# A change to a kernel

A Trainium2 kernel in raw Bass. Each change is traced through the code before it is run; then its result is given, and at the end why.

## The inputs

The reference program's inputs, by name, type and shape:

~~~text
x: float32 [6250, 128]
src: int32 [100000]
dst: int32 [100000]
edge_attr_64: float32 [100000, 64]
edge_type_64: int32 [100000]
edge_weight: float32 [100000]
node_vec: float32 [6250]
L0_gnn_W_node: float32 [128, 128]
L0_gnn_b_node: float32 [128]
L0_gnn_W_edge: float32 [64, 128]
L0_gnn_b_edge: float32 [128]
L0_gnn_lyr_We: float32 [2, 128, 128]
L0_gnn_lyr_be: float32 [2, 128]
L0_gnn_lyr_W: float32 [2, 128, 128]
L0_gnn_att_src: float32 [2, 128]
L0_gnn_att_dst: float32 [2, 128]
L0_gnn_lyr_bias: float32 [2, 128]
L1_gnn_W: float32 [128, 128]
L1_gnn_b: float32 [128]
L2_gnn_rel_table: float32 [64, 128]
L2_gnn_Wq: float32 [128, 128]
L2_gnn_bq: float32 [128]
L2_gnn_Wk: float32 [128, 128]
L2_gnn_bk: float32 [128]
L2_gnn_Wv: float32 [128, 128]
L2_gnn_bv: float32 [128]
L2_gnn_W1: float32 [257, 128]
L2_gnn_b1: float32 [128]
L2_gnn_W2: float32 [128, 1]
L2_gnn_b2: float32 [1]
L2_gnn_time_coeff: float32 []
L3_gnn_W_in: float32 [128, 128]
L3_gnn_b_in: float32 [128]
L3_gnn_W_msg: float32 [128, 128]
L3_gnn_W_ih: float32 [384, 128]
L3_gnn_b_ih: float32 [384]
L3_gnn_W_hh: float32 [384, 128]
L3_gnn_b_hh: float32 [384]
L3_gnn_W_out: float32 [128, 128]
L3_gnn_b_out: float32 [128]
~~~

## The kernel

This version passes the check below. Parts that the changes do not touch are left out, as marked.

~~~python
from contextlib import ExitStack, contextmanager
import numpy as np
import concourse.bass as bass
from concourse import mybir
F32 = mybir.dt.float32
I32 = mybir.dt.int32
BF16 = mybir.dt.bfloat16
ALU = mybir.AluOpType
ACT = mybir.ActivationFunctionType
AX = mybir.AxisListType.X
P = 128
N = 6250
E = 100000
D = 128
BLOCKS = -(-N // P)
QUADS = -(-BLOCKS // 4)
NBP = QUADS * 4
NPAD = NBP * P
GT = 4
GE = GT * P
GROUPS = -(-E // GE)
HALF_G = GROUPS // 2
TILES = GROUPS * GT
V = GROUPS + BLOCKS - 1
VC = -(-V // P)
VP = VC * P
FULL = E // GE
REST = E - FULL * GE
PAD = GE - REST
NO_NODE = 8191
BIG = float(2.0 ** 100)
RING = 4
SLOTS = 14
KEEP = 7
WSLOTS = 16
WCOLS = D + 3
EARLY = 5
KEPT_FIRST = 12
KEPT_PREP = 36
KEPT = ((KEPT_PREP, 115, 126), (0, 76, 86))
SLOPE = 0.2
EPS = 1e-5
HEADS = 8
HD = D // HEADS
SCALE = float(HD) ** -0.5
TYPES = 64
TP = 112
TC = TILES // TP
VT = TILES + BLOCKS - 1
ITERS = VT // GT
# ... lines 51 to 57 stand in the diff
        self.sem, self.n = sem, 0
    def inc(self, ins, by=1):
        ins.then_inc(self.sem, by)
        self.n += by
        return self.n
def build(nc, A, out):
    top = ExitStack()
    with top:
        def sb(stack, name, shape, dt=F32):
            return stack.enter_context(nc.sbuf_tensor(name, shape, dt))
        def ps(stack, name, shape, dt=F32):
            return stack.enter_context(nc.psum_tensor(name, shape, dt))
        used = []
        def sem(stack, name):
            s = stack.enter_context(nc.semaphore(name))
            used.append(s)
            return s
        @contextmanager
        def phase():
            with ExitStack() as st:
                used.clear()
                yield st
                with nc.Block() as block:
                    @block.gpsimd
                    def _(pool):
                        for s in used:
                            pool.sem_clear(s)
        ident = sb(top, "ident", [P, P])
        iota = sb(top, "iota", [P, P])
        x_n = sb(top, "x_n", [P, NBP * D])
        acc = sb(top, "acc", [P, NBP * D + 8])
        tmp = sb(top, "tmp", [P, WSLOTS * GT * WCOLS])
        dst_tab = sb(top, "dst_tab", [P, VP * GT])
        w_tab = sb(top, "w_tab", [P, VP * GT])
        blk_row = sb(top, "blk_row", [1, VP], I32)
        grp_row = sb(top, "grp_row", [1, VP], I32)
        src_g = sb(top, "src_g", [P, TILES], I32)
        dst_g = tmp[:, WSLOTS * GT * WCOLS - TILES:WSLOTS * GT * WCOLS].bitcast(I32)
        w_g = sb(top, "w_g", [P, TILES])
        slot_row = sb(top, "slot_row", [1, VP], I32)
        done_row = sb(top, "done_row", [1, GROUPS], I32)
        drel_v = sb(top, "drel_v", [P, VT])
        src_v = sb(top, "src_v", [P, VT], I32)
        tm_v = sb(top, "tm_v", [P, VT])
        blkv_row = sb(top, "blkv_row", [1, VT], I32)
        bank_row = sb(top, "bank_row", [1, VT], I32)
        ends_row = sb(top, "ends_row", [1, P], I32)
        pid = sb(top, "vt_pid", [P, 3])
        deg = sb(top, "deg", [P, NBP])
        edge_rows = nc.dram_tensor("edge_rows", (GROUPS, 4 * GE), I32).ap()
        dst_flat = nc.dram_tensor("dst_flat", (GROUPS * GE + 2,), I32).ap()
        dflat_v = nc.dram_tensor("dflat_v", (VT * P + 2,), I32).ap()
        cut_v = nc.dram_tensor("cut_v", (VT * P + 1,), BF16).ap()
        drel_rows = nc.dram_tensor("drel_rows", (VT, P), BF16).ap()
        typev_rows = nc.dram_tensor("typev_rows", (VT, P), BF16).ap()
        oh_dram = nc.dram_tensor("oh_dram", (ITERS * P, 2 * GE), BF16).ap()
        lo_rows = nc.dram_tensor("lo_rows", (GROUPS, 2 * GE), BF16).ap()
        edge_v = nc.dram_tensor("edge_v", (ITERS * P, GE), F32).ap()
        gat_tab = nc.dram_tensor("gat_tab", (NPAD, D), F32).ap()
        gcn_tab = nc.dram_tensor("gcn_tab", (NPAD, D), F32).ap()
        rel_tab = nc.dram_tensor("rel_tab", (NPAD, 2 * D), F32).ap()
        ggn_tab = nc.dram_tensor("ggn_tab", (NPAD, D), F32).ap()
        def row(ap):
            return ap.rearrange("(o f) -> o f", o=1)
        def load(n, shape, src_ap):
            t = sb(top, "w_" + n, shape)
            loads.append((t, src_ap))
            return t
        def col(ap):
            return ap.rearrange("(p o) -> p o", o=1)
        def rep(ap):
            return ap.partition_broadcast(P)
        loads = []
        w_node = load("node", [P, D], A["L0_gnn_W_node"])
        b_node = load("b_node", [P, 1], col(A["L0_gnn_b_node"]))
        w_lyr = load("lyr", [P, 2, D], A["L0_gnn_lyr_W"].rearrange("l k f -> k l f"))
        att = load("att", [P, 2, 2], None)
        b_lyr1 = load("b_lyr1", [P, D], rep(A["L0_gnn_lyr_bias"][1, :]))
        w_gcn = load("gcn", [P, D], A["L1_gnn_W"])
        b_gcn = load("b_gcn", [P, D], rep(A["L1_gnn_b"]))
# ... lines 138 to 195 left out
        before = sb(top, "vt_before", [TP, TC], I32)
# ... lines 197 to 227 left out
        with phase() as st:
# ... lines 229 to 248 left out
            ps_last = ps(st, "ps_last", [P, GROUPS])
            ps_blk = ps(st, "ps_blk", [1, VP])
            ps_grp = ps(st, "ps_grp", [1, VP])
            ps_slot = ps(st, "ps_slot", [1, VP])
            slotv = sb(st, "slotv", [P, VC])
            mult = sb(st, "mult", [P, GROUPS // SLOTS])
            ps_tr = ps(st, "ps_tr", [P, 2, GE])
# ... lines 256 to 275 left out
            with nc.Block() as block:
# ... lines 277 to 328 left out
                def _(pool):
                    g = nc.gpsimd
                    g.iota(giota[:, :], pattern=[[HALF_G, 2]], base=0, channel_multiplier=1).then_inc(s_cp, 1)
                    g.iota(viota[:, :], pattern=[[P, VC]], base=0, channel_multiplier=1).then_inc(s_cp, 1)
                    g.iota(iota_i[:, :], pattern=[[1, P]], base=0, channel_multiplier=0).then_inc(s_cp, 1)
# ... lines 334 to 352 left out
                def _(dve):
# ... lines 354 to 369 left out
                    link(v.tensor_copy(iota[:, :], iota_i[:, :]))
# ... lines 371 to 382 left out
                    link(v.tensor_scalar(mult[:, :], iota[:, 0:M], float(SLOTS), None, ALU.mult))
# ... lines 384 to 424 left out
                def _(pe):
                    pe.wait_ge(s_cp, 5)
                    pe.wait_ge(s_last, 1)
                    for c in range(2):
                        i = nc.tensor.matmul(ps_last[:, c * HALF_G:(c + 1) * HALF_G],
                                             last[:, c:c + 1].to_broadcast([HALF_G, P]), ident[0:HALF_G, 0:HALF_G],
# ... lines 431 to 458 left out
        hi_g = sb(gat, "hi_g", [P, 2, TILES])
        wslot_row = sb(gat, "wslot_row", [1, VT], I32)
        COLS = 3
        gx = sb(gat, "gx", [P, COLS, TILES])
        zx = sb(gat, "zx", [P, NBP * COLS])
# ... lines 464 to 467 left out
        with phase() as st:
            s_x = sem(st, "x_in")
            hi_i = tmp[:, TC * VT:TC * VT + 2 * TILES].bitcast(I32).rearrange("p (a t) -> p a t", a=2)
# ... lines 471 to 505 left out
            ps_t = [ps(st, f"ps_wt{i}", [P, 512]) for i in range(2)]
            ps_v = [ps(st, f"vt_psv{i}", [P, 2, 512]) for i in range(2)]
            ps_r = [ps(st, f"vt_psr{i}", [P, 512]) for i in range(2)]
# ... lines 509 to 535 left out
            with nc.Block() as block:
                @block.sync
                def _(sp):
# ... lines 539 to 548 left out
                    for i in range(3):
                        sp.dma_start(bkp[i:i + 1, :].rearrange("o (t d) -> o t d", d=D), bk_piece[0:1, i, :].unsqueeze(1).to_broadcast([1, GT, D])).then_inc(s_bkp, 16)
# ... lines 551 to 559 left out
                def _(pool):
                    g = nc.gpsimd
                    g.iota(tcol_i[:, :], pattern=[[1, TC]], base=0, channel_multiplier=TC).then_inc(s_io, 1)
                    g.iota(viota_i, pattern=[[1, VT]], base=0, channel_multiplier=0).then_inc(s_io, 1)
                    g.iota(vch_i[:, :], pattern=[[VR, RC]], base=0, channel_multiplier=1).then_inc(s_io, 1)
                    g.iota(pid_i[:, :], pattern=[[0, 2]], base=0, channel_multiplier=1).then_inc(s_io, 1)
                    keep_gathers(pool, A["x"], KEPT_FIRST, KEPT_PREP - KEPT_FIRST, k_land, k_st)
                @block.tensor
                def _(pe):
# ... lines 569 to 587 left out
                    mm(ps_t[(NT + 1) % 2][:, 0:2], b_node[:, 0:1].to_broadcast([P, P]), att_w[:, 0, :], start=True, stop=True).then_inc(s_wt, 1)
# ... lines 589 to 595 left out
                    mm(ps_t[(NT + 1) % 2][:, 0:D + 2], b_col[:, 0:1].to_broadcast([P, P]), w_gat1[:, :], start=True, stop=True).then_inc(s_wt, 1)
# ... lines 597 to 601 left out
                    mm(ps_t[NT % 2][:, 0:D], b_in[:, 0:1].to_broadcast([P, P]), w_msg[:, :], start=True, stop=True).then_inc(s_wt, 1)
                    pe.wait_ge(s_ids, 1)
                    pe.wait_ge(s_OH, TC)
                    table(0, lambda t: ids_t[:, t, 2 * P:2 * P + 1].to_broadcast([TP, P]))
# ... lines 606 to 670 left out
                def _(dve):
# ... lines 672 to 683 left out
                    v.tensor_copy(ids_t[:, :, 2 * P:2 * P + 1], tcol_i[:, :].unsqueeze(2))
# ... lines 685 to 733 left out
                    v.tensor_scalar(bank_row[:, :], blkv_row[:, :], BANKS - 1, None, ALU.bitwise_and)
# ... lines 735 to 753 left out
                    wide_b = bch[:, :].unsqueeze(2).to_broadcast([VR, RC, P])
# ... lines 755 to 764 left out
                    v.tensor_scalar(scol[:, :].unsqueeze(2), sd[:, :, 0:1], c_sd[:, 0:1], None, ALU.add)
                    v.tensor_scalar(dcol[:, :].unsqueeze(2), sd[:, :, 1:2], c_sd[:, 1:2], None, ALU.add)
                    dve.wait_ge(s_er2, 1)
                    link(v.tensor_copy(ends_row[:, :], ps_r[0][0:1, 0:P]))
        def quad(t, q, width=D):
            return t[:, bass.ds(q * (4 * width), 4 * width)]
        def table_rows(tab, q):
            return tab[bass.ds(q * (4 * P), 4 * P), :].rearrange("(j p) c -> p j c", p=P)
        def wide(ap, n):
            return ap.unsqueeze(2).to_broadcast([P, ap.shape[1], n])
        def gat_between():
            with phase() as st:
# ... lines 777 to 780 left out
                ps_a = [ps(st, f"n_psa{i}", [P, 4 * P]) for i in range(2)]
                ps_c = [ps(st, f"n_psc{i}", [P, 4, 256]) for i in range(2)]
# ... lines 783 to 789 left out
                with nc.Block() as block:
# ... lines 791 to 808 left out
                    def _(dve):
                        v = nc.vector
                        for q in range(QUADS + 2):
# ... lines 812 to 820 left out
                            if q >= 2:
# ... lines 822 to 825 left out
                                v.tensor_tensor(gsb[:, n % 2, :, :], ps_c[n % 2][:, :, 0:D], c_two[:, 0:D].unsqueeze(1).to_broadcast([P, 4, D]), ALU.add)
                                v.tensor_scalar(scol[:, n * 4:n * 4 + 4].unsqueeze(2), ps_c[n % 2][:, :, D:D + 1], c_two[:, D:D + 1], None, ALU.add)
                                v.tensor_scalar(dcol[:, n * 4:n * 4 + 4].unsqueeze(2), ps_c[n % 2][:, :, D + 1:D + 2], c_two[:, D + 1:D + 2], None,
# ... lines 829 to 871 left out
        def group_of(eng, v):
            return eng.value_load(grp_row[0:1, bass.ds(v, 1)], min_val=0, max_val=GROUPS - 1)
        def slot_of(eng, v):
            return eng.value_load(slot_row[0:1, bass.ds(v, 1)], min_val=0, max_val=SLOTS - 1)
        def landed(name, slots=SLOTS):
            return [top.enter_context(nc.semaphore(f"{name}_landed{k}")) for k in range(slots)]
# ... lines 878 to 886 left out
        def gat_logits(l):
            with phase() as st:
# ... lines 889 to 891 left out
                oh = sb(st, f"g{l}_oh", [P, RING, 2 * GE], BF16)
# ... lines 893 to 898 left out
                u = tmp[:, 0:TILES]
                ps_c = [ps(st, f"g{l}_psc{i}", [P, 2 * GT, 64]) for i in range(2)]
# ... lines 901 to 917 left out
                with nc.Block() as block:
                    @block.gpsimd
                    def _(pool):
                        nc.gpsimd.iota(pid_i[:, :], pattern=[[0, 1]], base=0, channel_multiplier=1).then_inc(s_pid, 1)
# ... lines 922 to 926 left out
                    def _(act):
# ... lines 928 to 931 left out
                        def digits(g, k):
                            act.dma_start(trow[:, k % RING, :], lo_rows[bass.ds(g, 1), :].to_broadcast([P, 2 * GE])).then_inc(s_lo[k % RING], 16)
                        def onehot(i, k, more):
# ... lines 935 to 939 left out
                            nc.scalar.activation(oh[:, k, GE:2 * GE], sq[:, k % 2, :], ACT.Relu, scale=-1.0, bias=1.0).then_inc(s_oh2, 1)
# ... lines 941 to 955 left out
                    def _(dve):
                        v = nc.vector
                        def onehot(g, k, r):
                            dve.wait_ge(s_lo[k % RING], r * 16 + 16)
                            dve.wait_ge(s_c, g + 1)
                            v.tensor_scalar(oh[:, k % RING, 0:GE], trow[:, k % RING, 0:GE], pid[:, :], None, ALU.is_equal).then_inc(s_oh, 1)
                        def match(g, k):
                            hi = hi_g[:, :, bass.ds(g * GT, GT)].unsqueeze(3).to_broadcast([P, 2, GT, NBP])
                            dve.wait_ge(s_pick, g + 1)
                            v.tensor_tensor(eq[:, k % 2, :, :, :], iota[:, 0:NBP].unsqueeze(1).unsqueeze(1).to_broadcast([P, 2, GT, NBP]), hi,
# ... lines 966 to 974 left out
                        def add(g, k):
                            dve.wait_ge(s_pick, g + 3)
                            v.tensor_tensor(u[:, bass.ds(g * GT, GT)], pick[:, k % 2, 0, :], pick[:, k % 2, 1, :], ALU.add).then_inc(s_u, 1)
# ... lines 978 to 1017 left out
                        v.tensor_copy(gx[:, 2, :], w_g[:, :]).then_inc(s_u, 1)
                        v.scalar_tensor_tensor(gx[:, 0, :], u[:, :], SLOPE, u[:, :], ALU.mult, ALU.max).then_inc(s_u, 1)
                        dve.wait_ge(s_u, GROUPS + 2)
                    @block.tensor
                    def _(pe):
                        pe.sem_inc(s_c, RING)
                        pe.wait_ge(s_part, 10)
                        for i in range(0, GROUPS // RING):
                            for k in range(RING):
# ... lines 1027 to 1030 left out
                                for a in range(2):
                                    for t in range(GT):
                                        for n in range(3):
                                            m = nc.tensor.matmul(ps_c[k % 2][:, a * GT + t, 0:NBP], oh[:, k, a * GE + t * P:a * GE + (t + 1) * P],
                                                                 part[:, a, n, :], start=(n == 0), stop=(n == 2))
                                m.then_inc(s_c, 1)
        def segment_softmax(name, x, heads, last_max=None, aside=None, kept=None):
            tiles, flat = TILES, dst_flat
# ... lines 1039 to 1042 left out
            with phase() as st:
# ... lines 1044 to 1056 left out
                ps_x = [ps(st, f"{name}_psx{i}", [P, 512]) for i in range(2)]
                ps_e = ps(st, name + "_pse", [1, 2, P])
                ps_s = ps(st, name + "_pss", [P, 1])
# ... lines 1060 to 1188 left out
        def rel_softmax():
# ... lines 1190 to 1194 left out
            with phase() as st:
# ... lines 1196 to 1206 left out
                ps_x = [ps(st, f"rel_sm_psx{i}", [P, 512]) for i in range(2)]
                ps_e = ps(st, "rel_sm_pse", [1, 4, P])
                ps_s = ps(st, "rel_sm_pss", [P, 2])
# ... lines 1210 to 1280 left out
                        link(v.memset(first[:, :, :], 0.0))
                        v.memset(f3[:, 0, :, 0:1], LOW)
                        v.memset(f3[:, 1, :, CH - 1:CH], LOW)
                        v.memset(give[:, :, :], LOW)
                        dve.wait_ge(s_cut, 16 * 2 * HEADS)
                        dve.wait_ge(s_xc, len(parts))
                        scan(one, xs, 0, LOW).then_inc(s_c, 1)
                        scan(two, xs, 1, LOW).then_inc(s_c, 1)
                        c.n += 2
                        dve.wait_ge(s_c, c.n)
                        dve.wait_ge(s_in, 1)
                        v.tensor_tensor(ends[:, 1:2], inner[:, :], cut[:, 0:1], ALU.min)
                        v.tensor_tensor(ends[:, 3:4], inner[:, :], cut[:, W:W + 1], ALU.min)
                        v.tensor_copy(ends[:, 0:1], one[:, W - 1:W])
                        v.tensor_copy(ends[:, 2:3], two[:, 0:1]).then_inc(s_t, 1)
                        dve.wait_ge(s_e, 1)
                        link(v.tensor_copy(rows_[:, :, :], ps_e[:, :, :]))
                        r4 = rows_[:, :, :].rearrange("o (w i) r -> o w i r", i=2)
                        link(v.tensor_tensor(r4[:, :, 1, :], r4[:, :, 1, :], first[:, :, :], ALU.add))
                        v.tensor_tensor_scan(first[:, 0, :], rows_[:, 1, :], rows_[:, 0, :], LOW, ALU.add, ALU.max)
                        link(v.tensor_tensor_scan(first[:, 1, ::-1], rows_[:, 3, ::-1], rows_[:, 2, ::-1], LOW, ALU.add, ALU.max))
                        g3 = give[:, :, :].rearrange("o w (h c) -> o w h c", c=CH)
                        v.tensor_copy(g3[:, 0, :, 1:CH], f3[:, 0, :, 0:CH - 1])
                        v.tensor_copy(g3[:, 1, :, 0:CH - 1], f3[:, 1, :, 1:CH]).then_inc(s_g, 1)
                        dve.wait_ge(s_s, 1)
                        link(v.tensor_copy(start[:, :], ps_s[:, :]))
                        link(scan(two, xs, 0, start[:, 0:1]))
                        link(scan(one, two, 1, start[:, 1:2]))
                        for j, m in parts:
                            piece = slice(j * P, (j + m) * P)
                            v.tensor_tensor(xs[:, piece], xs[:, piece], one[:, piece], ALU.subtract).then_inc(s_m, 1)
        def gat_sums(l):
            es = sb(gat, f"f{l}_self", [P, NBP])
            has = sb(gat, f"f{l}_has", [P, NBP])
            me = sb(gat, f"f{l}_max", [P, NBP])
            mm_ = sb(gat, f"f{l}_all_max", [P, NBP])
            z = sb(gat, f"f{l}_z", [P, NBP])
            def finish(dve, act, s_ch, s_e):
                z3 = zx[:, :].rearrange("p (b c) -> p b c", c=COLS)
                def flat(c):
                    return z3[:, :, c:c + 1].rearrange("p b o -> p (b o)")
                if dve is None:
                    for t in (of_sum, of_self):
                        act.wait_ge(s_ch, F_EXP)
                        nc.scalar.activation(t[:, :], t[:, :], ACT.Exp).then_inc(s_e, 1)
                    return
                v = nc.vector
                c = Count(s_ch)
                def link(ins):
                    dve.wait_ge(s_ch, c.inc(ins))
                link(v.tensor_tensor(z[:, :], scol[:, :], dcol[:, :], ALU.add))
                link(v.scalar_tensor_tensor(es[:, :], z[:, :], SLOPE, z[:, :], ALU.mult, ALU.max))
                link(v.tensor_scalar(has[:, :], flat(0), 0.0, None, ALU.is_gt))
                if l == 0:
                    v.tensor_copy(has_in[:, :], has[:, :])
                link(v.tensor_scalar(me[:, :], has[:, :], -1.0, 1.0, ALU.mult, ALU.add))
                link(v.tensor_tensor(me[:, :], me[:, :], es[:, :], ALU.mult))
                link(v.tensor_tensor(has[:, :], has[:, :], flat(1), ALU.mult))
                link(v.tensor_tensor(me[:, :], me[:, :], has[:, :], ALU.add))
                link(v.tensor_tensor(mm_[:, :], me[:, :], es[:, :], ALU.max))
                link(v.tensor_tensor(of_sum[:, :], me[:, :], mm_[:, :], ALU.subtract))
                link(v.tensor_tensor(of_self[:, :], es[:, :], mm_[:, :], ALU.subtract))
                assert c.n == F_EXP
                dve.wait_ge(s_e, 2)
                link(v.tensor_tensor(z[:, :], flat(0), of_sum[:, :], ALU.mult))
                link(v.tensor_tensor(z[:, :], z[:, :], of_self[:, :], ALU.add))
                link(v.reciprocal(z[:, :], z[:, :]))
                link(v.tensor_tensor(of_sum[:, :], of_sum[:, :], z[:, :], ALU.mult))
                link(v.tensor_tensor(of_self[:, :], of_self[:, :], z[:, :], ALU.mult))
                if l == 0:
                    link(v.tensor_scalar(deg[:, :], flat(2), 1.0, None, ALU.add))
            LOADED = 4
            first = KEPT[l][2]
            live = GROUPS - first
            def added(j):
                return GT * (j * (ITERS - 28) // live)
            with phase() as st:
                vr = sb(st, f"e{l}_values", [P, LOADED, GT, D])
                oh = sb(st, f"e{l}_oh", [P, RING, GT, P])
                zero = sb(st, f"e{l}_zero", [P, WCOLS])
# ... lines 1361 to 1367 stand in the diff
                s_o = sem(st, f"e{l}_visits_added")
                s_ev = sem(st, f"e{l}_banks_free")
                s_tk = sem(st, f"e{l}_blocks_taken")
                s_fin = sem(st, f"e{l}_finish")
                s_e = sem(st, f"e{l}_finish_exp")
                with nc.Block() as block:
                    @block.gpsimd
                    def _(pool):
                        keep_gathers(pool, gat_src(l), first, live, k_land, k_st, s_o, added)
                    @block.sync
                    def _(sp):
                        def bring(g):
                            if g >= LOADED:
                                sp.wait_ge(s_wv, g + 1 - LOADED)
                            if g >= first:
                                sp.wait_ge(k_st[(g - first) % KEEP], ((g - first) // KEEP + 1) * 16)
                            sp.dma_start(vr[:, g % LOADED, :, :], edge_v[g * P:(g + 1) * P, :].rearrange("p (t d) -> p t d", d=D)).then_inc(s_val[g % LOADED], 16)
                        c = 0
                        for j in range(live):
                            while c < min(3 * j + LOADED, first + j - 2):
                                bring(c)
                                c += 1
                            keep_store(sp, first + j, j // KEEP, j % KEEP, k_land, k_st)
                        for g in range(c, GROUPS):
                            bring(g)
                    @block.vector
                    def _(dve):
                        v = nc.vector
                        def step(i, k):
                            n = i * WSLOTS + k
                            if n >= RING:
                                dve.wait_ge(s_o, i * (WSLOTS * GT) + (k + 1 - RING) * GT)
                            if n < GROUPS:
# ... lines 1401 to 1412 stand in the diff
                            for k in range(WSLOTS):
                                step(i, k)
                        for k in range(WSLOTS):
                            step(GROUPS // WSLOTS, k)
                        dve.wait_ge(s_tk, BLOCKS)
                        finish(dve, None, s_fin, s_e)
                    @block.tensor
                    def _(pe):
                        for i in range(0, ITERS // RING):
                            for k in range(RING):
                                n = i * RING + k
                                if k % 2 == 0:
                                    newest = pe.value_load(blkv_row[0:1, bass.ds(n * GT + (2 * GT - 1), 1)], min_val=0, max_val=BLOCKS - 1)
                                    banks = several(mybir.EngineType.PE, bank_row[0:1, bass.ds(n * GT, 2 * GT)], BANKS - 1)
                                    slots = several(mybir.EngineType.PE, wslot_row[0:1, bass.ds(n * GT, 2 * GT)], WSLOTS * GT - 1)
                                    pe.wait_ge(s_ev, newest + 1)
                                pe.wait_ge(s_wv, n + 1)
                                for t in range(GT):
                                    bank, slot = banks[k % 2 * GT + t], slots[k % 2 * GT + t]
                                    nc.tensor.matmul(ps_b[:, bass.ds(bank, 1), 0:WCOLS].rearrange("p o d -> p (o d)"), oh[:, k, t, :],
                                                     wv[:, bass.ds(slot, 1), :].rearrange("p o d -> p (o d)"),
                                                     start=False, stop=True, skip_group_check=True).then_inc(s_o, 1)
                    @block.scalar
                    def _(act):
                        f = nc.scalar.activation
                        act.wait_ge(s_zero, 1)
                        for k in range(BANKS):
                            f(ps_b[:, k, 0:WCOLS], zero[:, :], ACT.Copy).then_inc(s_ev, 1)
                        for b in range(BLOCKS):
                            n = act.value_load(ends_row[0:1, b:b + 1], min_val=1, max_val=VT)
                            act.wait_ge(s_o, n)
                            f(acc[:, b * D:(b + 1) * D], ps_b[:, b % BANKS, 0:D], ACT.Copy)
                            f(zx[:, b * COLS:(b + 1) * COLS], ps_b[:, b % BANKS, D:WCOLS], ACT.Copy).then_inc(s_tk, 1)
                            act.wait_ge(s_tk, b + 1)
                            f(ps_b[:, b % BANKS, 0:WCOLS], zero[:, :], ACT.Copy).then_inc(s_ev, 1)
                        finish(None, act, s_fin, s_e)
        F_EXP = 10
        def add_bias(v, b, q):
            part = blocks3(x_n)[:, q * 4:q * 4 + 4, :]
            v.tensor_tensor(part, part, b[:, :].unsqueeze(1).to_broadcast([P, 4, D]), ALU.add)
        def blocks3(t):
            return t[:, 0:NBP * D].rearrange("p (b d) -> p b d", d=D)
        def norm_nodes(name, gather_in, w, width, stores, take_act, take_dve, begin=None, fetch=None):
            with phase() as st:
                tot = sb(st, f"{name}_sum", [P, NBP])
                nm = sb(st, f"{name}_minus_mean", [P, NBP])
                var = sb(st, f"{name}_var", [P, NBP])
                sd = sb(st, f"{name}_sd", [P, NBP])
                off = sb(st, f"{name}_off", [P, NBP])
                junk = sb(st, f"{name}_junk", [P, 4, D])
                xT = sb(st, f"{name}_xT", [P, 2, 4 * P])
                gsb = sb(st, f"{name}_gsb", [P, 2, 4, D])
                ps_a = [ps(st, f"{name}_psa{i}", [P, 4 * P]) for i in range(2)]
                ps_c = [ps(st, f"{name}_psc{i}", [P, 4, 256]) for i in range(2)]
                s_pre = sem(st, f"{name}_start")
                s_act = sem(st, f"{name}_start_act")
                s_a = sem(st, f"{name}_sums_ready")
                s_in = sem(st, f"{name}_in_chain")
                s_nm = sem(st, f"{name}_mean_ready")
                s_sq = sem(st, f"{name}_squares_ready")
                s_sd = sem(st, f"{name}_sd_ready")
                s_r = sem(st, f"{name}_scales_chain")
                s_x = sem(st, f"{name}_normed")
                s_tr = sem(st, f"{name}_transposed")
                s_xT = sem(st, f"{name}_xT_ready")
                s_mm = sem(st, f"{name}_products_done")
                s_eva = sem(st, f"{name}_taken_act")
                s_evd = sem(st, f"{name}_taken_dve")
                s_ch = sem(st, f"{name}_take_chain")
                s_st = [sem(st, f"{name}_stored{k}") for k in range(2)]
                s_own = [sem(st, f"{name}_own_rows{q}") for q in range(QUADS)] if fetch is not None else None
                def four(t, q):
                    return t[:, q * 4:q * 4 + 4]
                def qd(t, q):
                    return t[:, q * 4 * D:(q + 1) * 4 * D]
                def blk(t, b):
                    return t[:, b * D:(b + 1) * D]
                with nc.Block() as block:
                    @block.vector
                    def _(dve):
# ... lines 1493 to 1609 left out
        def ggn_take(dve, v, q, ps_c, gsb, s_eva, s_ch):
            return v.tensor_tensor(gsb, ps_c[:, :, 0:D], bias_ggn[:, :].unsqueeze(1).to_broadcast([P, 4, D]), ALU.add)
# ... lines 1612 to 1630 left out
        def ggn_edges():
            with phase() as st:
                rows = sb(st, f"ggn_rows", [P, SLOTS, GT, D])
                oh = sb(st, f"ggn_oh", [P, 2, GT, P])
                ps_o = [ps(st, f"ggn_pso{i}", [P, 512]) for i in range(2)]
# ... lines 1636 to 1641 left out
                ps_a = [ps(st, f"ggn_psa{i}", [P, 4 * P]) for i in range(2)]
                ps_b = [ps(st, f"ggn_psb{i}", [P, 4 * P]) for i in range(2)]
# ... lines 1644 to 1647 left out
                ps_d = [ps(st, f"ggn_psd{i}", [P, 4 * P]) for i in range(2)]
                s_d = sem(st, "ggn_candidate_done")
                s_dc = sem(st, "ggn_candidate_taken")
                with nc.Block() as block:
# ... lines 1652 to 1659 left out
                    def _(dve):
                        v_ = nc.vector
                        def front(v, k):
                            for t in range(GT):
                                col_ = bass.ds(v * GT + t, 1)
                                i = v_.tensor_scalar(oh[:, k % 2, t, :], iota[:, :], dst_tab[:, col_], None, ALU.is_equal)
                            i.then_inc(s_oh, 1)
                        def back(v, k):
                            b = dve.value_load(blk_row[0:1, bass.ds(v, 1)], min_val=0, max_val=BLOCKS - 1)
                            dve.wait_ge(s_acc, v + 2)
                            dve.wait_ge(s_o, v + 1 + RING)
                            ab = acc[:, bass.ds(b * D, D)]
# ... lines 1672 to 1694 left out
                    def _(act):
                        f = nc.scalar.activation
                        for q in range(QUADS + 2):
# ... lines 1698 to 1702 left out
                            if 1 <= q <= QUADS:
                                act.wait_ge(s_h, q)
                                f(quad(tmp, q - 1), ps_b[(q - 1) % 2][:, :], ACT.Identity, bias=b_in[:, :]).then_inc(s_hc, 1)
# ... lines 1706 to 1711 left out
                    def _(pe):
                        for q in range(QUADS + 2):
# ... lines 1714 to 1719 left out
                            if 1 <= q <= QUADS:
# ... lines 1721 to 1724 left out
                                nc.tensor.matmul(ps_b[n % 2][:, :], w_inT[:, :], xT[:, n % 2, :], start=True, stop=True).then_inc(s_h, 1)
# ... lines 1726 to 1731 left out
                        for i in range(0, V // RING):
                            for k in range(RING):
# ... lines 1734 to 1739 left out
                                for t in range(GT):
                                    m = nc.tensor.matmul(ps_o[k % 2][:, 0:D], oh[:, k % 2, t, :], rows[:, bass.ds(slot, 1), t, :].rearrange("p o d -> p (o d)"),
                                                         start=(t == 0), stop=(t == GT - 1))
                                m.then_inc(s_o, 1)
        def gcn_edges():
            with phase() as st:
                rows = sb(st, "gcn_rows", [P, SLOTS, GT, D])
                oh = sb(st, "gcn_oh", [P, 2, GT, P])
# ... lines 1748 to 1761 left out
                ps_o = [ps(st, f"gcn_pso{i}", [P, 512]) for i in range(2)]
                ps_r = [ps(st, f"pre_psr{i}", [P, 512]) for i in range(2)]
# ... lines 1764 to 1777 left out
                with nc.Block() as block:
# ... lines 1779 to 1786 left out
                    def _(act):
# ... lines 1788 to 1792 left out
                        def digits(n, k):
                            act.dma_start(dig[:, k, 0:GE], d_rows[bass.ds(n, 1), :].to_broadcast([P, GE])).then_inc(s_dig[k], 16)
                            act.dma_start(dig[:, k, GE:2 * GE], t_rows[bass.ds(n, 1), :].to_broadcast([P, GE])).then_inc(s_dig[k], 16)
                        def static(i, k, more):
                            n = i * RING + k
                            act.wait_ge(s_ohr, n + 1)
                            act.dma_start(oh_dram[bass.ds(n * P, P), :], oh2[:, k, :]).then_inc(s_ost[k], 16)
# ... lines 1800 to 1802 left out
                            f(nvv[:, bass.ds(n * GT, GT), :], ps_n[k % 2], ACT.Copy).then_inc(s_nvc, 1)
# ... lines 1804 to 1820 left out
                    def _(dve):
# ... lines 1822 to 1826 left out
                        for i in range(3):
                            link(v.tensor_copy(nvp[:, :, i:i + 1], left.unsqueeze(2)))
# ... lines 1829 to 1831 left out
                        def front(n, k):
                            for t in range(GT):
                                col_ = bass.ds(n * GT + t, 1)
                                i = v.tensor_scalar(oh[:, k % 2, t, :], iota[:, :], dst_tab[:, col_], w_tab[:, col_], ALU.is_equal, ALU.mult)
                            i.then_inc(s_oh, 1)
                        def back(n, k):
                            b = dve.value_load(blk_row[0:1, bass.ds(n, 1)], min_val=0, max_val=BLOCKS - 1)
                            dve.wait_ge(s_acc, n + 2)
                            dve.wait_ge(s_o, n + 1 + RING)
                            ab = acc[:, bass.ds(b * D, D)]
# ... lines 1842 to 1873 left out
                        v.tensor_tensor(tm_v[:, :].unsqueeze(2), nvv[:, :, 0:1], tm_v[:, :].unsqueeze(2), ALU.subtract).then_inc(s_tm, 1)
# ... lines 1875 to 1882 left out
                    def _(pe):
                        mm = nc.tensor.matmul
                        pe.sem_inc(s_acc, 2)
                        def body(n, k):
# ... lines 1887 to 1891 left out
                            for t in range(GT):
                                m = mm(ps_o[k % 2][:, 0:D], oh[:, k % 2, t, :], rows[:, bass.ds(slot, 1), t, :].rearrange("p o d -> p (o d)"),
                                       start=(t == 0), stop=(t == GT - 1))
                            m.then_inc(s_o, 1)
                        def static(i, k):
# ... lines 1897 to 1900 left out
                            blocks = several(mybir.EngineType.PE, blkv_row[0:1, bass.ds(n * GT, GT)], BLOCKS - 1)
                            for t, b in enumerate(blocks):
                                m = mm(ps_n[k % 2][:, t, :], oh2[:, k, t * P:(t + 1) * P], nvp[:, bass.ds(b, 1), :].rearrange("p o n -> p (o n)"),
# ... lines 1904 to 1927 left out
        def ggn_gates():
            with phase() as st:
# ... lines 1930 to 1934 left out
                ps_a = ps(st, "gru_psa", [P, 4 * P])
                ps_r = [ps(st, f"gru_psr{i}", [P, 4 * P]) for i in range(2)]
                ps_z = [ps(st, f"gru_psz{i}", [P, 4 * P]) for i in range(2)]
                ps_n = ps(st, "gru_psn", [P, 4 * P])
                ps_c = [ps(st, f"gru_psc{i}", [P, 4, D]) for i in range(2)]
# ... lines 1940 to 2116 left out
        def rel_take_dve(dve, v, q, ps_c, gsb, s_eva, s_ch):
# ... lines 2118 to 2127 left out
            v.scalar_tensor_tensor(rest[:, q % 2, :, :], ps_c[:, :, D:2 * D], SCALE, b_q[:, :].unsqueeze(1).to_broadcast([P, 4, D]),
# ... lines 2129 to 2133 left out
            return v.tensor_tensor(gsb, ps_c[:, :, 0:D], b_1[:, :].unsqueeze(1).to_broadcast([P, 4, D]), ALU.add)
        def rel_scores():
            with phase() as st:
                rows = sb(st, "s_rows", [P, RING, GT, 2 * D])
                oh = sb(st, "s_oh", [P, RING, 2 * GE], BF16)
# ... lines 2139 to 2147 left out
                ps_r = [ps(st, f"s_psr{i}", [P, GT, 2 * D]) for i in range(2)]
                ps_q = ps(st, "s_psq", [P, GT, D])
                ps_t = ps(st, "s_pst", [P, GE])
                ps_k = ps(st, "s_psk", [P, GT, D])
                ps_v = ps(st, "s_psv", [P, GT, D])
# ... lines 2153 to 2181 left out
                with nc.Block() as block:
# ... lines 2183 to 2190 left out
                    def _(sp):
                        def onehots(n):
                            sp.dma_start(oh[:, n % RING, :], oh_dram[n * P:(n + 1) * P, :]).then_inc(s_oh[n % RING], 16)
# ... lines 2194 to 2204 left out
                    def _(dve):
# ... lines 2206 to 2217 left out
                        def messages(i, k, d):
# ... lines 2219 to 2221 left out
                            v.scalar_tensor_tensor(gc[:, :], ga[:, h, :], 1.0, tm_v[:, bass.ds(n * GT, GT)], ALU.add, ALU.mult).then_inc(s_gc, 1)
# ... lines 2223 to 2228 left out
                        def scores(i, k):
# ... lines 2230 to 2236 left out
                            v.tensor_reduce(score[:, :, bass.ds(n * GT, GT)].rearrange("p h t -> p t h"),
# ... lines 2238 to 2250 left out
                    def _(pe):
                        mm = nc.tensor.matmul
                        def relations(i, k, d):
# ... lines 2254 to 2258 left out
                            for t in range(GT):
                                w = oh[:, s, GE + t * P:GE + (t + 1) * P]
# ... lines 2261 to 2263 left out
                        def queries(i, k, d):
                            n, s, _ = at(i, k, d)
                            blocks = several(mybir.EngineType.PE, blkv_row[0:1, bass.ds(n * GT, GT)], BLOCKS - 1)
                            if n >= 1:
                                pe.wait_ge(s_qe, n)
                            for t, b in enumerate(blocks):
                                for p_ in range(3):
                                    m = mm(ps_q[:, t, :], oh[:, s, T[t]], q_parts[p_][:, bass.ds(b * D, D)], start=(p_ == 0), stop=(p_ == 2))
# ... lines 2272 to 2310 left out
                    def _(act):
                        f = nc.scalar.activation
                        def scaled(i, k, d):
# ... lines 2314 to 2318 left out
                            for t in range(GT):
                                m = f(hm[:, h, t, :], ps_r[h][:, t, D:2 * D], ACT.Copy, scale=tm_v[:, bass.ds(n * GT + t, 1)])
# ... lines 2321 to 2367 left out
        def rel_sums():
            W = D + HEADS
            with phase() as st:
                vr = sb(st, "r_values", [P, RING, GT, D])
                oh = sb(st, "r_oh", [P, RING, GT, P])
                wv = sb(st, "r_wv", [P, RING, GT, W])
                zero = sb(st, "r_zero", [P, W])
                ps_b = ps(st, "r_psb", [P, BANKS, 512])
# ... lines 2376 to 2383 left out
                with nc.Block() as block:
                    @block.sync
                    def _(sp):
                        def bring(n, k):
                            sp.dma_start(vr[:, k, :, :], edge_v[bass.ds(n * P, P), :].rearrange("p (t d) -> p t d", d=D)).then_inc(s_val[k], 16)
# ... lines 2389 to 2395 left out
                    def _(pool):
                        def weights(i, k):
# ... lines 2398 to 2400 left out
                            nc.gpsimd.tensor_copy(wv[:, k, :, D:W], score[:, :, bass.ds(n * GT, GT)].rearrange("p h t -> p t h")).then_inc(s_we, 1)
# ... lines 2402 to 2407 left out
                    def _(dve):
                        v = nc.vector
                        def step(i, k):
# ... lines 2411 to 2413 left out
                            v.tensor_tensor(oh[:, k, :, :], iota[:, :].unsqueeze(1).to_broadcast([P, GT, P]),
                                            drel_v[:, bass.ds(n * GT, GT)].unsqueeze(2).to_broadcast([P, GT, P]), ALU.is_equal)
                            dve.wait_ge(s_val[k], i * 16 + 16)
                            dve.wait_ge(s_we, n + 1)
                            v.tensor_tensor(wv[:, k, :, 0:D].rearrange("p t (h d) -> p t h d", h=HEADS),
                                            vr[:, k, :, :].rearrange("p t (h d) -> p t h d", h=HEADS),
                                            wv[:, k, :, D:W].unsqueeze(3).to_broadcast([P, GT, HEADS, HD]), ALU.mult).then_inc(s_wv, 1)
# ... lines 2421 to 2429 left out
                    def _(pe):
                        for i in range(0, rounds):
                            for k in range(RING):
                                n = i * RING + k
                                if k % 2 == 0:
                                    newest = pe.value_load(blkv_row[0:1, bass.ds(n * GT + (2 * GT - 1), 1)], min_val=0, max_val=BLOCKS - 1)
                                    banks = several(mybir.EngineType.PE, bank_row[0:1, bass.ds(n * GT, 2 * GT)], BANKS - 1)
                                    pe.wait_ge(s_ev, newest + 1)
                                pe.wait_ge(s_wv, n + 1)
                                for t, bank in enumerate(banks[0:GT] if k % 2 == 0 else banks[GT:2 * GT]):
                                    nc.tensor.matmul(ps_b[:, bass.ds(bank, 1), 0:W].rearrange("p o d -> p (o d)"), oh[:, k, t, :], wv[:, k, t, :],
                                                     start=False, stop=True, skip_group_check=True).then_inc(s_o, 1)
                    @block.scalar
                    def _(act):
                        f = nc.scalar.activation
                        act.wait_ge(s_zero, 1)
                        for k in range(BANKS):
                            f(ps_b[:, k, 0:W], zero[:, :], ACT.Copy).then_inc(s_ev, 1)
                        for b in range(BLOCKS):
                            n = act.value_load(ends_row[0:1, b:b + 1], min_val=1, max_val=VT)
                            act.wait_ge(s_o, n)
                            f(acc[:, b * D:(b + 1) * D], ps_b[:, b % BANKS, 0:D], ACT.Copy)
                            f(zrel[:, b * HEADS:(b + 1) * HEADS], ps_b[:, b % BANKS, D:W], ACT.Copy).then_inc(s_tk, 1)
                            act.wait_ge(s_tk, b + 1)
                            f(ps_b[:, b % BANKS, 0:W], zero[:, :], ACT.Copy).then_inc(s_ev, 1)
                        act.wait_ge(s_ev, BANKS + BLOCKS)
        gat_logits(0)
        segment_softmax("g0_sm", gx[:, 0:1, :], 1, gx[:, 1, :], None, (gat_src(0), KEPT[0][1], KEPT[0][2]))
# ... lines 2458 to 2460 left out
        segment_softmax("g1_sm", gx[:, 0:1, :], 1, gx[:, 1, :], None, (gat_src(1), KEPT[1][1], KEPT[1][2]))
# ... lines 2462 to 2501 left out
~~~

## The check

Each version is built for the chip and then run in the instruction-level simulator with its race detector on. The run must end, and the outputs must be finite and agree with the reference within bounds. A version can fail by a data race, a semaphore race, a deadlock, NaN or inf, wrong values, a read of memory that it has not written, or a refusal by the build. The simulator fills memory that was never written with NaN and refuses most reads of bytes that still belong to an earlier tile.

## Change 1, to the kernel above

~~~diff
--- before.py
+++ after.py
@@ -51,7 +51,7 @@
 HV = VT // 2
 VR = 104
 RC = VT // VR
-BANKS = 8
+BANKS = 4
 WIDTH = P * TC
 class Count:
     def __init__(self, sem):
@@ -1361,7 +1361,12 @@
                 wv = tmp[:, :].rearrange("p (s w) -> p s w", w=WCOLS)
                 wv4 = wv.rearrange("p (g t) w -> p g t w", t=GT)
                 ps_b = ps(st, f"e{l}_psb", [P, BANKS, 512])
+                ps_w = ps(st, f"e{l}_psw", [P, 2, 512])
+                ps_i = ps(st, f"e{l}_psi", [P, 512])
+                iota_p = ps_i[:, 0:P]
+                HALF = TILES // 2
                 k_land, k_st = keep_sems(st, f"e{l}")
+                s_fixed = sem(st, f"e{l}_weights_in_psum")
                 s_val = [sem(st, f"e{l}_val{k}") for k in range(LOADED)]
                 s_zero = sem(st, f"e{l}_zero_ready")
                 s_wv = sem(st, f"e{l}_weighted_ready")
@@ -1401,12 +1406,16 @@
                                 dve.wait_ge(s_val[k % LOADED], i * (WSLOTS // LOADED * 16) + (k // LOADED + 1) * 16)
                                 w = gx[:, :, bass.ds(n * GT, GT)]
                                 v.tensor_copy(wv4[:, k, :, D:WCOLS], w.rearrange("p h t -> p t h"))
-                                v.tensor_tensor(wv4[:, k, :, 0:D], vr[:, k % LOADED, :, :], w[:, 0, :].unsqueeze(2).to_broadcast([P, GT, D]), ALU.mult)
-                            v.tensor_tensor(oh[:, k % RING, :, :], iota[:, :].unsqueeze(1).to_broadcast([P, GT, P]),
+                                w_p = ps_w[:, n * GT // HALF, n * GT % HALF:n * GT % HALF + GT]
+                                v.tensor_tensor(wv4[:, k, :, 0:D], vr[:, k % LOADED, :, :], w_p.unsqueeze(2).to_broadcast([P, GT, D]), ALU.mult)
+                            v.tensor_tensor(oh[:, k % RING, :, :], iota_p.unsqueeze(1).to_broadcast([P, GT, P]),
                                             drel_v[:, bass.ds(n * GT, GT)].unsqueeze(2).to_broadcast([P, GT, P]), ALU.is_equal).then_inc(s_wv, 1)
                         v.memset(zero[:, :], 0.0).then_inc(s_zero, 1)
                         v.memset(acc[:, BLOCKS * D:NBP * D], 0.0)
                         v.memset(zx[:, BLOCKS * COLS:NBP * COLS], 0.0)
+                        v.tensor_copy(iota_p, iota[:, :]).then_inc(s_fixed, 1)
+                        v.tensor_copy(ps_w[:, :, 0:HALF], gx[:, 0, :].rearrange("p (b c) -> p b c", c=HALF)).then_inc(s_fixed, 1)
+                        dve.wait_ge(s_fixed, 2)
                         for k in range(WSLOTS):
                             step(0, k)
                         for i in range(1, GROUPS // WSLOTS):
~~~

### Trace

1. The diff by hunk.
   - `BANKS` goes from 8 to 4. It touches `bank_row`, both `ps_b` tensors (`gat_sums`, `rel_sums`), the bounds in `several`, the zeroing loops, the `b % BANKS` indices, and the last wait of `rel_sums`.
   - `gat_sums` gains `ps_w` [P, 2, 512], `ps_i` [P, 512], the view `iota_p`, `HALF`, and semaphore `s_fixed`.
   - `step` takes its multiply weights from `ps_w` and its comparison row from `ps_i`.
   - Two copies on the vector queue fill these, each incrementing `s_fixed`, with a wait for 2.

2. PSUM space. `ps_b` is now 4 × 2048 = 8192 bytes per partition, `ps_w` is 4096 and `ps_i` 2048, so 14336 of 16384 bytes, or seven banks. The old `ps_b` filled all eight, so no outer PSUM tensor can be live in this phase. The three tensors are whole numbers of banks and share none. In `rel_sums`, `ps_b` only shrinks. Space closes.

3. Numbers. BLOCKS = 49, GROUPS = 196, TILES = 784, VT = 784 + 48 = 832, ITERS = 208, HALF = 392. `blkv_row & 3` gives 0..3 and equals `b % 4` on the scalar queue. The bounds `BANKS - 1` passed to `several` follow. Both sides of the bank mapping move together.

4. Does `pe.wait_ge(s_ev, newest + 1)` still protect a reused bank? The initial loop gives `s_ev` = 4, enough for blocks 0..3. Block 4 needs 5: that count is reached when the scalar queue has copied block 0 out and zeroed bank 0. Block 20 needs 21 = 4 + 17, meaning blocks 0..16 are zeroed, and 16 is the last owner of bank 0. Block 48 needs 49 = 4 + 45, which includes block 44. The formula is independent of BANKS as long as exactly BANKS initial increments precede. The increment rides on the zeroing activation, which follows `act.wait_ge(s_tk, b + 1)`, so both reads are behind it. The engine-attached increment fires at completion, and the scalar queue is strict FIFO.

5. Can the smaller ring deadlock? The wait is made once for eight visits. A cycle needs those eight visits to contain block `newest - 4`, since its `ends_row` count would then lie behind the waiting instruction. That is five different blocks within eight visits, so three intervening whole blocks in at most six visits. There are 100000 / 49 ≈ 2041 edges in an average block, about 16 tiles, so an ordinary pair sees one or two blocks. The last block has 6250 − 48·128 = 106 nodes and, at an even spread, about 1700 edges. The graph's data are not printed, but an ordinary spread of edges leaves wide margin. At the first trip `newest` is 0 and needs one zeroed bank; at the last it is at most 48 and needs 49 of the 53 increments. No cycle follows.

6. Does the scalar queue's collection wait on something newly delayed? It waits for `s_o >= n`, where `n` is the end of block b. The tensor queue can finish block b once it has passed the pair containing its last visit, and that pair asks for at most blocks through `newest - 4`, all older than b in the case above. The vector queue waits on `s_o`, and the pool gathers take `s_o` through `added`; neither is waited on by the collection except through visits. The dependence still runs forward.

7. Bank conflicts. Tensor writes and scalar accesses stay in `ps_b`. The vector queue touches `ps_w` and `ps_i` only. The Trainium skill's PSUM page forbids different engines meeting in one bank and quadrant, and the seven banks are split between them. Inside `ps_b`, a block being written and the block being collected have distinct residues mod 4 by step 4's wait. This closes.

8. Accumulation bits. All matmuls here use `start=False`. After zeroing, a matmul adds to 0.0 or overwrites where the bit is clear, and both give the same value. Bits left by another phase are harmless. `ps_w` and `ps_i` are written only by the vector engine and read back as plain data, so bits do not matter there.

9. Operand legality. The multiply has `vr` in SBUF and `w_p` in PSUM; the comparison has `iota_p` in PSUM and `drel_v` in SBUF. The limit of one PSUM tensor input per vector instruction holds for both. Both fills write fp32 into PSUM, the allowed width. The `ps_w` fill steps 512 words between two banks within a partition; dim 0 alone selects partitions, and the skill records vector writes with that step.

10. Shapes and indices. `gx[:, 0, :]` is [P, 784], split as [P, 2, 392], matching `ps_w[:, :, 0:392]`. `n` is a Python integer. n = 0 gives bank 0, columns 0:4; n = 97 gives 388:392; n = 98 gives bank 1, 0:4; n = 195 gives 780 − 392 = 388:392. As 392 = 98·4, no group straddles. For n = 196..207 the `if n < GROUPS` branch is skipped, so no index 2 occurs. `w_p` is [P, 4], then [P, 4, 1], broadcast to [P, 4, 128]. `iota_p` has `iota`'s shape and exact fp32 values.

11. Are the fills finished before the first read? Each increments `s_fixed` on completion, and `dve.wait_ge(s_fixed, 2)` stands before `step(0, 0)`. Only these two instructions increment it, and nobody else waits, so 2 has one meaning. `sem(st, ...)` enters it in `used`, so the phase's second block clears it. The sources `iota` and `gx` are older: `gx[:, 0, :]` was already read by the first step without an in-phase wait, its producer sits in the previous phase, and no printed line of `gat_sums` writes it. The copies therefore hold the same weights for the whole phase.

12. Neighbours. `zero`'s memset retains its own increment ahead of the fills, so the scalar zeroing is not held behind them. `w` is still defined for the copy into the last three columns of `wv4`. The one-hot still increments `s_wv`, after the multiply on the same in-order queue, as before.

13. `rel_sums`: zeroing yields 4, collections yield 49, and `act.wait_ge(s_ev, BANKS + BLOCKS)` asks for 53, which is reached. Its pairwise wait is that of step 4.

14. Weighing. No fault emerged. The riskiest new access is the `ps_w` read in `step(0, 0)`, closed by `dve.wait_ge(s_fixed, 2)`; the remaining exposure is the four-bank ring, closed by `pe.wait_ge(s_ev, newest + 1)` with blocks of some 16 tiles. The forecast is a pass, with small residual risk from unprinted uses of BANKS and the data spread.

Verdict before the run: it passes the check (chance of passing: 90 in 100).

### Result

The version passed the check. It also gave the right result on a Trainium2 chip.

## Why change 1 passed

A near version failed with a data race:

~~~text
PsumBankConflict: PSUM bank conflict (core 0): Activation WRITE(e0_psb) and the earlier DVE WRITE(e0_psb) both use PSUM bank 0, partitions 0-31, and nothing orders them: the earlier instruction is DVE instruction #1167 and engine Activation is only synchronized with DVE instructions through #1164.
Prior Instruction I-14262 : DVE TensorCopy out=[dt.float32@e0_psb_set+144:[[4096, 128], [1, 128]]] in=[dt.float32@iota_set:[[128, 128], [1, 128]]]  update:S[e0_weights_in_banks]++1
[cut]
~~~

From that version to this one:

~~~diff
--- before.py
+++ after.py
@@ -52,5 +52,5 @@
 VR = 104
 RC = VT // VR
-BANKS = 8
+BANKS = 4
 WIDTH = P * TC
 class Count:
@@ -1362,9 +1362,10 @@
                 wv4 = wv.rearrange("p (g t) w -> p g t w", t=GT)
                 ps_b = ps(st, f"e{l}_psb", [P, BANKS, 512])
-                IN_BANK = TILES // (BANKS - 1)
-                iota_p = ps_b[:, 0, 144:144 + P]
-                gx_p = ps_b[:, 1:BANKS, 144:144 + COLS * IN_BANK].rearrange("p b (h c) -> p b h c", h=COLS)
+                ps_w = ps(st, f"e{l}_psw", [P, 2, 512])
+                ps_i = ps(st, f"e{l}_psi", [P, 512])
+                iota_p = ps_i[:, 0:P]
+                HALF = TILES // 2
                 k_land, k_st = keep_sems(st, f"e{l}")
-                s_gx = sem(st, f"e{l}_weights_in_banks")
+                s_fixed = sem(st, f"e{l}_weights_in_psum")
                 s_val = [sem(st, f"e{l}_val{k}") for k in range(LOADED)]
                 s_zero = sem(st, f"e{l}_zero_ready")
@@ -1404,7 +1405,8 @@
                             if n < GROUPS:
                                 dve.wait_ge(s_val[k % LOADED], i * (WSLOTS // LOADED * 16) + (k // LOADED + 1) * 16)
-                                w = gx_p[:, n * GT // IN_BANK, :, n * GT % IN_BANK:n * GT % IN_BANK + GT]
+                                w = gx[:, :, bass.ds(n * GT, GT)]
                                 v.tensor_copy(wv4[:, k, :, D:WCOLS], w.rearrange("p h t -> p t h"))
-                                v.tensor_tensor(wv4[:, k, :, 0:D], vr[:, k % LOADED, :, :], w[:, 0, :].unsqueeze(2).to_broadcast([P, GT, D]), ALU.mult)
+                                w_p = ps_w[:, n * GT // HALF, n * GT % HALF:n * GT % HALF + GT]
+                                v.tensor_tensor(wv4[:, k, :, 0:D], vr[:, k % LOADED, :, :], w_p.unsqueeze(2).to_broadcast([P, GT, D]), ALU.mult)
                             v.tensor_tensor(oh[:, k % RING, :, :], iota_p.unsqueeze(1).to_broadcast([P, GT, P]),
                                             drel_v[:, bass.ds(n * GT, GT)].unsqueeze(2).to_broadcast([P, GT, P]), ALU.is_equal).then_inc(s_wv, 1)
@@ -1412,8 +1414,7 @@
                         v.memset(acc[:, BLOCKS * D:NBP * D], 0.0)
                         v.memset(zx[:, BLOCKS * COLS:NBP * COLS], 0.0)
-                        v.tensor_copy(iota_p, iota[:, :]).then_inc(s_gx, 1)
-                        for h in range(COLS):
-                            v.tensor_copy(gx_p[:, :, h, :], gx[:, h, :].rearrange("p (b c) -> p b c", c=IN_BANK)).then_inc(s_gx, 1)
-                        dve.wait_ge(s_gx, COLS + 1)
+                        v.tensor_copy(iota_p, iota[:, :]).then_inc(s_fixed, 1)
+                        v.tensor_copy(ps_w[:, :, 0:HALF], gx[:, 0, :].rearrange("p (b c) -> p b c", c=HALF)).then_inc(s_fixed, 1)
+                        dve.wait_ge(s_fixed, 2)
                         for k in range(WSLOTS):
                             step(0, k)
~~~

The riskiest point is the vector queue's use of PSUM beside the collection. The scalar queue starts zeroing banks after `act.wait_ge(s_zero, 1)`, and the `zero` memset gives that count before the fills are issued.

In the near version `iota_p = ps_b[:, 0, 144:144 + P]` lay in bank 0 beside the 131 accumulator columns. Its copy is DVE #1167, while the scalar engine was synchronized only through #1164. The printed order (the `zero` memset, two more memsets, then the copy) fits those numbers. Disjoint columns do not help: the Trainium skill's PSUM page and the message both judge by bank and partitions.

Here `ps_i = ps(st, f"e{l}_psi", [P, 512])` and `ps_w` take three whole banks that only the vector queue touches. `BANKS = 4` makes room: 4 + 2 + 1 = 7 of 8. Ordering the fills alone would probably not have saved the near version, since each `step` would still read banks that matmuls write (not run).

The shorter ring holds through `pe.wait_ge(s_ev, newest + 1)`: 4 initial increments plus one per zeroed block mean that block `newest - 4` has been taken and cleared before its bank is reused. The fills reach their readers through `dve.wait_ge(s_fixed, 2)`.

The trace in hindsight. The forecast was right. Step 7 decided it: it put the vector queue's tensors and `ps_b` in separate banks, and step 4 closed bank reuse inside `ps_b`. The counts recompute: 14336 bytes, 832 visits, 53 increments, HALF 392, and n = 98 starting bank 1.



Step 5 rested on an assumed spread of edges, because five blocks within eight visits would block the pair wait. The run settles that for the test's graph only. Step 11 leaned partly on `gx` having been read earlier without a wait in the phase. `gat_logits` prints one write of `gx[:, 0, :]`, but the lines of `segment_softmax`, the phase just before, that would show its last write are not printed. The passing run found no race there. The chip run also gave the right result.

To carry over. When vector-engine data moves into PSUM beside an accumulator ring, check that it shares no bank with columns that the tensor or scalar engine touches, and check which instruction the other engine's start wait really covers. If the ring is shortened to make room, recount the reuse wait and how many blocks one wait can span.
